# A change to a kernel

A Trainium2 kernel in raw Bass. Each change is traced through the code before it is run; then its result is given, and at the end why.

## The inputs

From the reference program:

~~~python
kernel_name = 'mk_adaln_ffn_d2_seqx_r8_8e9ffb'
~~~

The reference program's inputs, by name, type and shape:

~~~text
x: float32 [128, 32, 128]
cond_8: float32 [128, 8]
L0_cond_W_base: float32 [128, 128]
L0_cond_b_base: float32 [128]
L0_cond_As: float32 [8, 16, 128]
L0_cond_Bs: float32 [8, 128, 16]
L0_ffn_kernel: bfloat16 [128, 128]
L0_ffn_input_scale: float32 [1]
L0_ffn_kernel_scale: float32 [1]
L0_ffn_bias: bfloat16 [128]
L1_cond_weight: float32 [8, 128, 128]
L1_cond_mask: float32 [128, 128]
L1_cond_bias: float32 [128]
L1_ffn_ln1_g: float32 [128]
L1_ffn_ln1_b: float32 [128]
L1_ffn_ln2_g: float32 [128]
L1_ffn_ln2_b: float32 [128]
L1_ffn_wq: float32 [128, 128]
L1_ffn_bq: float32 [128]
L1_ffn_wk: float32 [128, 128]
L1_ffn_bk: float32 [128]
L1_ffn_wv: float32 [128, 128]
L1_ffn_bv: float32 [128]
L1_ffn_wo: float32 [128, 128]
L1_ffn_bo: float32 [128]
L1_ffn_gate_w: float32 [128, 8]
L1_ffn_gate_b: float32 [8]
L1_ffn_w1: float32 [8, 128, 512]
L1_ffn_b1: float32 [8, 512]
L1_ffn_w2: float32 [8, 512, 128]
L1_ffn_b2: float32 [8, 128]
~~~

## The kernel

This version passes the check below. Parts that the changes do not touch are left out, as marked.

~~~python
from contextlib import ExitStack
import numpy as np
import concourse.bass as bass
from concourse import mybir
F32 = mybir.dt.float32
BF16 = mybir.dt.bfloat16
U32 = mybir.dt.uint32
ALU = mybir.AluOpType
ACT = mybir.ActivationFunctionType
AX = mybir.AxisListType
P = 128
B, S, H = 128, 32, 128
N_TOK = B * S
# ... lines 14 to 17 left out
E, F = 8, 512
EPS = 1e-5
CHUNK = 512
NC = N_TOK // CHUNK
CB = CHUNK // S
NG = CHUNK // P
GB = P // S
HQ = 4
NI = H // 32
FB = F // P
# ... lines 28 to 39 stand in the diff
    [("lora_a", H), ("w_base", H), ("lora_b", H), ("lora_w", B), ("b_base", 1), ("s_in", 1), ("s_k", 1)],
    [("mask_o", 16), ("y_rep", B), ("mix_w", G * H), ("mix_mask", G * H)],
# ... lines 42 to 48 stand in the diff
def build(nc, x_t, packs, w1, kernel8, bias8, out):
    ctx = ExitStack()
    with ctx:
        def sb(name, shape, dt=F32):
            return ctx.enter_context(nc.sbuf_tensor(name, shape, dt))
        names = """in0 in1 in2 in3 in8 consts mix_masked setup setup2 bias8_out bias_mm x_in0 x_in1
            h_mm hs u_mm u_out uv uvs pow2 guard gv q8 y_mm y_out yb2 x1 ybd wb_mm wb_out
# ... lines 56 to 63 stand in the diff
                return
            eng.wait_ge(sem[name], value)
        def wait_turn(eng, name, s, u, turns):
            wait(eng, f"{name}{u}", (16 // turns) * (s - u) + 16)
# ... lines 68 to 70 left out
        col = {}
# ... lines 72 to 89 left out
        upper_b = sb("upper_b", [P, P], BF16)
        pad = sb("pad", [P, ROW])
        base = sb("base", [P, 2, E])
# ... lines 93 to 119 left out
        hn_t = sb("hn_t", [P, CHUNK])
# ... lines 121 to 132 left out
        o_t = sb("o_t", [P, NG, GB, S])
# ... lines 134 to 138 left out
        hn2_t = sb("hn2_t", [P, CHUNK])
        lg = sb("lg", [P, NG, E])
        lmax = sb("lmax", [P, NG])
        oh = sb("oh", [P, NG, E])
        oh_b = sb("oh_b", [P, NG, E], BF16)
        pos = sb("pos", [P, NG, E])
        slot_f = sb("slot_f", [P, NG])
# ... lines 146 to 158 stand in the diff
        mid = [sb(f"mid{n}", [P, FB, P]) for n in range(2)]
        res = [sb(f"res{n}", [P, H]) for n in range(4)]
        ob = [sb(f"ob{n}", [P, H]) for n in range(4)]
        id_u = [sb(f"id_u{n}", [P, 1], U32) for n in range(4)]
        so = ctx.enter_context(nc.psum_tensor("so", [P, 4, 512], F32))
        dn = [ctx.enter_context(nc.psum_tensor(f"d{n}", [P, 512], F32)) for n in range(4)]
        routed = nc.dram_tensor("routed", [(E + 1) * REGION, ROW], F32).ap()
        def groups(ap):
# ... lines 167 to 172 stand in the diff
            done = sem["setup"]
# ... lines 174 to 202 left out
        def setup2_dve(dve):
            done = sem["setup2"]
            dve.wait_ge(sem["in2"], 16)
            dve.tensor_scalar(bv_b[:, :], ones_b[:, :], col["bv"], None, ALU.mult).then_inc(done, 1)
            dve.tensor_scalar(bk_mask[:, :], col["mask_h"], col["bk"], None, ALU.mult).then_inc(done, 1)
            dve.tensor_copy(upper_b[:, :], col["upper"]).then_inc(done, 1)
# ... lines 209 to 371 stand in the diff
                wait(pool, "fin", s - 3)
                wait(pool, f"stored{u}", 4 * (s - u))
# ... lines 374 to 391 stand in the diff
            if between:
                between(eng)
# ... lines 394 to 403 left out
        def _(sp):
# ... lines 405 to 407 left out
            def iteration(a, n, j, m, p):
                if a is not None:
                    wait(sp, "x1", a - 1)
                    sp.dma_start(xb[:, p, :], x_t[:, bass.ds(a * CHUNK, CHUNK)]).then_inc(sem[f"x_in{p}"], 16)
# ... lines 412 to 422 stand in the diff
                    mm = pe.matmul(dn[MIX_BANK[k]][:, u * 256:(u + 1) * 256], col["mix_w"][:, blk * P:(blk + 1) * P],
                                   ybd[:, :, :].rearrange("p o b -> p (o b)"), start=True, stop=True)
                mm.then_inc(sem["wb_mm"], 1)
# ... lines 426 to 444 left out
            def iteration(a, n, j, m, p):
# ... lines 446 to 457 left out
                if m is not None:
# ... lines 459 to 464 stand in the diff
                    mm.then_inc(sem["wo_mm"], 1)
                if j is not None:
                    wait(pe, "o_t", j)
                    wait(pe, "q_out", j + 1)
# ... lines 469 to 474 stand in the diff
                    if m is not None:
                        wait(pe, "o_t", m + 1)
# ... lines 477 to 491 left out
                if m is not None:
                    wait(pe, "hn2", NG * (m + 1))
                    wait(pe, "xp", m + 1)
                    for g in range(NG):
                        mm = pe.transpose(dn[3][:, g * P:(g + 1) * P], rows[:, g, 0:H], col["ident"])
# ... lines 497 to 502 stand in the diff
                    wait(pe, "wb_out", 4 * a + 1)
                    mix(a, 2)
                    if m is not None:
                        wait(pe, "hn2_t", m + 1)
                    elif n is not None:
                        wait(pe, "v_out", n)
                    else:
                        pe.wait_ge(sem["setup2"], 5)
                    mix(a, 3)
                if m is not None:
                    wait(pe, "hn2_t", m + 1)
# ... lines 514 to 529 stand in the diff
                    wait(pe, "y_out", a if a is not None else NC)
                    for g in range(NG):
                        mm = pe.transpose(dn[2][:, g * P:(g + 1) * P], hn[:, g * P:(g + 1) * P], col["ident"])
# ... lines 533 to 535 left out
                if n is not None:
# ... lines 537 to 540 left out
                    for g in range(NG):
                        mm = pe.transpose(dn[3][:, g * P:(g + 1) * P], x1[:, q, g * P:(g + 1) * P], col["ident"])
                    mm.then_inc(sem["x1_tr"], 1)
                    wait(pe, "hn_t", n + 1)
# ... lines 545 to 557 stand in the diff
                    if m is not None:
                        wait(pe, "slot", 5 * m + 2)
                    pe.matmul(dn[0][:, :], col["wq"], hn_t[:, :], start=True, stop=True).then_inc(sem["qkv_mm"], 1)
# ... lines 561 to 570 left out
                if n is not None:
                    wait(pe, "x1_tok", n + 1)
                    for g in range(NG):
                        mm = pe.matmul(dn[3][:, g * P:(g + 1) * P], hn_t[:, g * P:(g + 1) * P], col["wv"],
                                       start=True, stop=True)
                    mm.then_inc(sem["qkv_mm"], 1)
# ... lines 577 to 591 stand in the diff
                    act.activation(pr[:, i, :], pr[:, i, :], ACT.Exp, scale=float(D) ** -0.5).then_inc(sem["sexp"], 1)
# ... lines 593 to 598 left out
            def iteration(a, n, j, m, p):
                q = 1 - p
                if a is not None:
# ... lines 602 to 607 left out
                    wait(act, "gv", a)
# ... lines 609 to 614 stand in the diff
                    for g in range(NG):
                        act.activation(rows[:, g, 0:H], xp[:, g * P:(g + 1) * P], ACT.Identity,
                                       bias=nmr2[:, g:g + 1], scale=rs2[:, 1, g:g + 1]).then_inc(sem["hn2"], 1)
                if j is not None:
                    exponentials(j, range(1, 2))
                if a is not None:
# ... lines 621 to 626 stand in the diff
                    act.activation(hn2_t[:, :], dn[3][:, :], ACT.Identity, bias=col["ln2_b"],
# ... lines 628 to 633 stand in the diff
                    wait(act, "nmr1", n + 1)
# ... lines 635 to 662 left out
                if a is not None:
                    wait(act, "y_mm", a + 1)
                    wait(act, "yb2", a)
                    act.activation(yb[:, :], dn[2][:, :], ACT.Copy, scale=s_out[:, 0:1]).then_inc(sem["y_out"], 1)
                if j is not None:
                    wait(act, "pv_mm", j + 1)
# ... lines 669 to 674 stand in the diff
                    act.activation(v[:, :, :], groups(dn[3][:, :]), ACT.Copy).then_inc(sem["v_out"], 1)
            def between(act):
                act.wait_ge(sem["setup2"], 5)
            act.wait_ge(sem["in8"], 32)
# ... lines 679 to 688 stand in the diff
                wait(dve, signal, 2 * NG * count + NG)
                hold(dve, "held_dve")
                for g in range(NG):
# ... lines 692 to 698 stand in the diff
                wait(dve, "pick", 6 * m + 2)
                dve.tensor_tensor(oh[:, :, :], lg[:, :, :], lmax[:, :].unsqueeze(2).to_broadcast([P, NG, E]),
# ... lines 701 to 707 left out
                dve.tensor_tensor(oh_b[:, :, :], lg[:, :, :], lmax[:, :].unsqueeze(2).to_broadcast([P, NG, E]),
                                  ALU.is_equal).then_inc(sem["pick"], 1)
# ... lines 710 to 718 stand in the diff
                wait(dve, "slot", 5 * m + 3)
                dve.tensor_reduce(slot_f[:, :], pos[:, :, :], AX.X, ALU.add).then_inc(sem["slot"], 1)
                wait(dve, "slot", 5 * m + 4)
                wait(dve, "scattered", 16 * NG * m)
                dve.tensor_copy(slot[:, :], slot_f[:, :]).then_inc(sem["slot"], 1)
# ... lines 724 to 743 left out
            def iteration(a, n, j, m, p):
# ... lines 745 to 755 left out
                if m is not None:
                    other_head(m, 3)
                    wait(dve, "diag", 3 * (m + 1))
                    wait(dve, "rt_mm", m + 1)
# ... lines 760 to 766 stand in the diff
                    wait(dve, "resid", m)
                    wait(dve, "hn2", NG * m)
                    dve.tensor_tensor(xp[:, :], dn[3][:, :], zb[:, q, :], ALU.add).then_inc(sem["xp"], 1)
                    wait(dve, "xp", m + 1)
                    norm(bn2, mv2, lambda g: xp[:, g * P:(g + 1) * P], "ln2", m)
                if j is not None:
                    shifted(j, range(0, 1))
                if m is not None:
# ... lines 775 to 780 stand in the diff
# ... lines 781 to 798 left out
                if j is not None:
                    turned(j, 2)
# ... lines 801 to 806 stand in the diff
# ... lines 807 to 819 left out
                if a is not None:
                    wait(dve, "q8", 2 * a + 1)
                    wait(dve, "y_mm", a)
                    dve.scalar_tensor_tensor(q8[:, :], magic[:, :], 1.5 * 2.0 ** -6, gv[:, :], ALU.max,
# ... lines 824 to 829 stand in the diff
                    wait(dve, "y_out", a + 1)
                    wait(dve, "x1", a)
                    dve.tensor_scalar(yb2[:, :], yb[:, :], bias8f[:, 0:1], None, ALU.add).then_inc(sem["yb2"], 1)
                if j is not None:
# ... lines 834 to 841 stand in the diff
            pool.memset(pad[:, 0:2 * H], 0.0).then_inc(sem["consts"], 1)
            pool.memset(pad[:, 2 * H:ROW], PAD_ID).then_inc(sem["consts"], 1)
            pool.memset(ybd[:, :, :], 0.0).then_inc(sem["consts"], 1)
# ... lines 845 to 851 stand in the diff
                pool.tensor_scalar(dst[:, 0, :], mean_var[:, :, 1], EPS, 1.0, ALU.add, ALU.mult).then_inc(sem[signal], 1)
                wait(pool, signal, 2 * count + 1)
                pool.tensor_tensor(dst[:, 1, :], dst[:, 0, :], minus_half[:, :], ALU.pow).then_inc(sem[signal], 1)
            def iteration(a, n, j, m, p):
# ... lines 856 to 873 left out
                                       ALU.add).then_inc(sem["resid"], 1)
# ... lines 875 to 896 left out
                if n is not None:
                    wait(pool, "z", n + 1)
                    wait(pool, "xp", n - 1)
# ... lines 900 to 905 stand in the diff
                    wait(pool, "slot", 5 * (m + 1))
# ... lines 907 to 910 left out
                                                rows[:, g, :], None).then_inc(sem["scattered"], 16)
                if a is not None:
                    wait(pool, "yb2", a + 1)
# ... lines 914 to 920 stand in the diff
        "ident": np.eye(P),
        "mask_o": (p[:, None] // G == np.arange(16)),
        "mask_h": (p[:, None] % 32 // D == np.arange(HQ)),
        "upper": (p[:, None] < p[None, :]),
        "ids": p[:, None] + P * np.arange(N_TOK // P),
        "region": np.broadcast_to(REGION * np.arange(E), (P, E)),
# ... lines 927 to 933 stand in the diff
# ... lines 934 to 977 left out
~~~

## The check

Each version is built for the chip and then run in the instruction-level simulator with its race detector on. The run must end, and the outputs must be finite and agree with the reference within bounds. A version can fail by a data race, a semaphore race, a deadlock, NaN or inf, wrong values, a read of memory that it has not written, or a refusal by the build. The simulator fills memory that was never written with NaN and refuses most reads of bytes that still belong to an earlier tile.

## Change 1, to the kernel above

~~~diff
--- before.py
+++ after.py
@@ -28,12 +28,17 @@
 ROW = 2 * H + 1
 REGION = N_TOK + P
 NT = (N_TOK + E * (P - 1)) // P
-NF = -(-NT // 4)
+SNAP = 6
+NT1 = SNAP * (CHUNK // P) - (E - 1)
+NT2 = NT - NT1
+NF1, NF2 = -(-NT1 // 4), -(-NT2 // 4)
+NEARLY = 2
 PAD_ID = 65536.0
 FP8_MAX_IN = 464.0
 F32_MAX = 3.4028234e38
 MIX_BANK = (1, 2, 1, 3)
-SCHED_STEPS = 20
+FIRST_STEPS, FIRST_PAIR = 20, 15
+SECOND_STEPS, SECOND_PAIR = 20, 15
 SETUP_STEPS = 13
 W1_WIDTH = F + FB + H
 PACK = [
@@ -42,7 +47,7 @@
     [("ident", P), ("wq", H), ("wk", H), ("wv", H), ("wo", H), ("gate_w", E), ("ln1_g", 1), ("ln1_b", 1),
      ("ln2_g", 1), ("ln2_b", 1), ("bq", 1), ("bk", 1), ("mask_h", HQ), ("mix_bias", H), ("bv", 1), ("bo", H),
      ("gate_b", E), ("upper", P), ("ids", N_TOK // P), ("region", E), ("rank8", E), ("tile_no", 1),
-     ("tile_at", 1), ("expert_no", E), ("octal", 4 * NF)],
+     ("tile_at", 1), ("expert_no", E), ("octal", 4 * NF2)],
     [("w2", E * F)],
 ]
 WIDTH = [sum(w for _, w in part) for part in PACK]
@@ -56,8 +61,8 @@
             z_mm x1_tr x1_tok z ln1 rstd1 nmr1 hn hn_tr hn_t qkv_mm q_out kx_out v_out zb
             s_mm smax ssub sexp st sums rsum recip rcx pv_mm rt_mm diag0 diag o_t
             wo_mm xp ln2 rstd2 nmr2 hn2 resid tr2 hn2_t gate_mm pick rank_mm ids slot scattered
-            sched pads rows_in0 rows_in1 rows_in2 rows_in3 w1_in0 w1_in1 w1_in2 w1_in3 t_tr t_xt mid_mm relu_a relu_v out_mm
-            tiles_tr res fin stored0 stored1 stored2 stored3 held_pe held_dve held_pool""".split()
+            sched1 sched2 pads rows_in0 rows_in1 rows_in2 rows_in3 w1_in0 w1_in1 w1_in2 w1_in3 t_tr t_xt mid_mm relu_a relu_v out_mm
+            tiles_tr1 tiles_tr2 res fin stored0 stored1 stored2 stored3 held_pe held_dve held_pool""".split()
         sem = {n: ctx.enter_context(nc.semaphore(n)) for n in names}
         def wait(eng, name, value):
             if isinstance(value, int) and value <= 0:
@@ -146,13 +151,15 @@
         slot = sb("slot", [P, NG], U32)
         sched = {n: sb(f"sched_{n}", shape) for n, shape in dict(
             n=[P, E], c0=[P, 2 * E], c1=[P, 2 * E], c2=[P, 2 * E], c3=[P, 2 * E], off=[P, E], le=[P, E],
-            none=[P, 1], of=[P, 2, E], pair=[P, 2], octal=[1, 4 * NF], fours=[1, NF + 1],
-            eights=[1, NF]).items()}
+            none=[P, 1], of=[P, 2, E], pair=[P, 2], octal=[1, 4 * NF2], fours=[1, NF2 + 1], fours1=[1, NF1 + 1],
+            eights=[1, NF2], taken=[P, E + 1], took=[P, E], region2=[P, E]).items()}
         sched["in"] = sb("sched_in", [P, E])
         count_u = sb("count_u", [P, E], U32)
         pad_row = sb("pad_row", [1, E], U32)
-        rows_u = sb("rows_u", [1, NT], U32)
-        eights_u = sb("eights_u", [1, NF], U32)
+        rows1_u = sb("rows1_u", [1, NT1], U32)
+        rows2_u = sb("rows2_u", [1, NT2], U32)
+        eights1_u = sb("eights1_u", [1, NF1], U32)
+        eights2_u = sb("eights2_u", [1, NF2], U32)
         rin = [sb(f"rin{n}", [P, ROW]) for n in range(4)]
         xt = [sb(f"xt{n}", [P, P]) for n in range(2)]
         w1s = [sb(f"w1s{n}", [P, W1_WIDTH]) for n in range(4)]
@@ -167,6 +174,10 @@
             return ap.rearrange("p (g n) -> p g n", g=NG)
         def over_groups(ap):
             return ap.unsqueeze(1).to_broadcast([P, NG, ap.shape[1]])
+        def gates(m):
+            return dn[3] if isinstance(m, int) and m >= NC - 2 else dn[0]
+        def turned_back(j):
+            return dn[3] if isinstance(j, int) and j == NC - 1 else dn[1]
         def heads_out(h):
             return so[:, :, :].rearrange("p b (g h s) -> p (b g) h s", g=NG, h=HQ)[:, :, h, :]
         def setup_dve(dve):
@@ -209,163 +220,213 @@
             dve.tensor_copy(base[:, 0, :], col["region"]).then_inc(done, 1)
             dve.wait_ge(sem["bias_mm"], 1)
             dve.tensor_tensor(bo2[:, :], dn[3][:, 0:H], col["bo"], ALU.add).then_inc(done, 1)
-        def tiles(step):
-            for t in range(NT):
-                step(t, t % 4)
         def expert_words(eng):
             words = {}
-            def expert(t):
-                n = t // 8
-                if n not in words:
-                    words[n] = eng.value_load(eights_u[0:1, 2 * n:2 * n + 1], min_val=0, max_val=2 ** 24 - 1)
-                return (words[n] >> (3 * (t % 8))) & 7
+            def expert(s):
+                table, n, k = (eights1_u, s // 8, s % 8) if s < NT1 else (eights2_u, (s - NT1) // 8, (s - NT1) % 8)
+                if (s < NT1, n) not in words:
+                    words[s < NT1, n] = eng.value_load(table[0:1, 2 * n:2 * n + 1], min_val=0, max_val=2 ** 24 - 1)
+                return (words[s < NT1, n] >> (3 * k)) & 7
             return expert
-        def last(s, ahead):
-            return s + ahead >= NT
+        def side(s):
+            return 0 if s < NEARLY else (s - NEARLY + 1) % 2
+        def before(s):
+            return s - 1 if s <= NEARLY - 1 else s - 2 if s > NEARLY else -1
+        def bank_mid(s, k):
+            n = 0 if k < 3 else 2
+            return dn[n][:, (k % 3) * P:(k % 3 + 1) * P] if side(s) == 0 else so[:, n, (k % 3) * P:(k % 3 + 1) * P]
+        def bank_turn(s):
+            return dn[1][:, 0:P] if side(s) == 0 else so[:, 1, 0:P]
+        def bank_out(s):
+            n = 2 if s < NT1 else 3
+            return dn[n][:, P:P + H] if side(s) == 0 else so[:, n, P:P + H]
+        def ends(s):
+            return s in (NT1 - 1, NT - 1)
         def pad_rows(eng, experts):
-            eng.wait_ge(sem["consts"], 9)
-            eng.wait_ge(sem["sched"], 1)
+            eng.wait_ge(sem["consts"], 10)
+            eng.wait_ge(sem["sched2"], 1)
             for e in experts:
                 row = eng.value_load(pad_row[0:1, e:e + 1], min_val=0, max_val=E * REGION)
                 eng.dma_start(routed[bass.ds(row, P), :], pad[:, :]).then_inc(sem["pads"], 16)
         def moe_sp(sp):
-            pad_rows(sp, range(0, E // 2))
-            sp.wait_ge(sem["sched"], SCHED_STEPS - 4)
-            sp.wait_ge(sem["pads"], 16 * (E + 1))
-            sp.wait_ge(sem["scattered"], 16 * NG * NC)
             expert = expert_words(sp)
-            def step(s, u):
-                row = sp.value_load(rows_u[0:1, s:s + 1], min_val=0, max_val=E * REGION)
+            def load(s):
+                u = s % 4
+                table, n = (rows1_u, s) if s < NT1 else (rows2_u, s - NT1)
+                row = sp.value_load(table[0:1, n:n + 1], min_val=0, max_val=E * REGION)
                 wait(sp, "res", 2 * (s - 3))
                 sp.dma_start(rin[u][:, :], routed[bass.ds(row, P), :]).then_inc(sem[f"rows_in{u}"], 16)
                 wait(sp, "mid_mm", s - 3)
                 wait(sp, "relu_a", 3 * (s - 3))
                 wait(sp, "relu_v", s - 3)
                 sp.dma_start(w1s[u][:, :], w1[bass.ds(expert(s) * P, P), :]).then_inc(sem[f"w1_in{u}"], 16)
-            sp.wait_ge(sem["sched"], SCHED_STEPS)
-            tiles(step)
+            sp.wait_ge(sem["sched1"], FIRST_STEPS)
+            sp.wait_ge(sem["scattered"], 16 * NG * SNAP)
+            for s in range(NT1):
+                load(s)
+            pad_rows(sp, range(0, E // 2))
+            sp.wait_ge(sem["sched2"], SECOND_STEPS)
+            sp.wait_ge(sem["pads"], 16 * (E + 1))
+            sp.wait_ge(sem["scattered"], 16 * NG * NC)
+            for s in range(NT1, NT):
+                load(s)
         def moe_pe(pe):
-            def turn(s, u):
-                wait_turn(pe, "rows_in", s, u, 4)
-                wait(pe, "t_xt", s - 1)
-                pe.transpose(dn[u % 2][:, 0:P], rin[u][:, 0:H], col["ident"]).then_inc(sem["t_tr"], 1)
-            def hidden(s, u):
+            expert = expert_words(pe)
+            def turn(s):
+                wait_turn(pe, "rows_in", s, s % 4, 4)
+                if s == 0:
+                    wait(pe, "o_t", NC - 1)
+                if s == NEARLY:
+                    wait(pe, "o_t", NC)
+                wait(pe, "t_xt", before(s) + 1)
+                pe.transpose(bank_turn(s), rin[s % 4][:, 0:H], col["ident"]).then_inc(sem["t_tr"], 1)
+            def hidden(s):
+                wait_turn(pe, "w1_in", s, s % 4, 4)
+                if s == 0:
+                    wait(pe, "slot", 5 * (NC - 2))
+                    wait(pe, "q_out", NC)
+                    wait(pe, "sched1", FIRST_STEPS)
+                if s == NEARLY:
+                    wait(pe, "o_t", NC)
                 wait(pe, "t_xt", s + 1)
-                wait_turn(pe, "w1_in", s, u, 4)
-                wait(pe, "relu_a", 3 * (s - 1))
-                wait(pe, "relu_v", s - 1)
+                wait(pe, "relu_a", 3 * (before(s) + 1))
                 for k in range(FB):
-                    mm = pe.matmul(so[:, 2 * (k // 3) + u % 2, (k % 3) * P:(k % 3 + 1) * P],
-                                   w1s[u][:, k * P:(k + 1) * P], xt[u % 2][:, :], start=True, stop=True)
+                    if k == 3:
+                        wait(pe, "relu_v", before(s) + 1)
+                        wait(pe, "fin", before(s) + 1 if s < NT1 else NT1)
+                    mm = pe.matmul(bank_mid(s, k), w1s[s % 4][:, k * P:(k + 1) * P], xt[s % 2][:, :], start=True, stop=True)
                 mm.then_inc(sem["mid_mm"], 1)
-            def output(s, u, e):
+            def output(s):
+                e = expert(s)
                 wait(pe, "relu_a", 3 * (s + 1))
                 wait(pe, "relu_v", s + 1)
-                wait(pe, "fin", s - 1)
+                wait(pe, "fin", before(s) + 1)
+                if s == NT1:
+                    wait(pe, "slot", 5 * NC)
+                    wait(pe, "sched2", SECOND_STEPS)
                 for k in range(FB):
-                    mm = pe.matmul(dn[2 + u % 2][:, 0:H], mid[u % 2][:, k, :],
-                                   col["w2"][:, bass.ds(e * F + k * H, H)], start=(k == 0), stop=(k == FB - 1))
+                    mm = pe.matmul(bank_out(s), mid[s % 2][:, k, :], col["w2"][:, bass.ds(e * F + k * H, H)],
+                                   start=(k == 0), stop=(k == FB - 1))
                 mm.then_inc(sem["out_mm"], 1)
-            expert = expert_words(pe)
-            def step(s, u):
-                e = expert(s)
-                if not last(s, 1):
-                    hidden(s + 1, (u + 1) % 4)
-                if not last(s, 2):
-                    turn(s + 2, (u + 2) % 4)
-                output(s, u, e)
-            pe.wait_ge(sem["slot"], 5 * NC)
-            pe.wait_ge(sem["resid"], NC)
-            pe.wait_ge(sem["o_t"], NC)
-            pe.wait_ge(sem["hn2_t"], NC)
-            pe.wait_ge(sem["sched"], SCHED_STEPS - 5)
+            def step(s):
+                if not ends(s):
+                    hidden(s + 1)
+                    if not ends(s + 1):
+                        turn(s + 2)
+                output(s)
+            return turn, hidden, output, step
+        def pairs_pe(pe, bank, name):
             for k in range(2):
-                mm = pe.transpose(dn[0][0:1, k * P:(k + 1) * P], sched["pair"][:, k:k + 1], col["ident"])
-            mm.then_inc(sem["tiles_tr"], 1)
-            pe.wait_ge(sem["sched"], SCHED_STEPS)
-            pe.wait_ge(sem["in3"], 16)
-            turn(0, 0)
-            hidden(0, 0)
-            turn(1, 1)
-            tiles(step)
+                mm = pe.transpose(bank[0:1, k * P:(k + 1) * P], sched["pair"][:, k:k + 1], col["ident"])
+            mm.then_inc(sem[name], 1)
         def moe_act(act):
-            def normed(s, u):
+            def normed(s):
                 wait(act, "t_tr", s + 1)
                 wait(act, "mid_mm", s - 1)
-                act.activation(xt[u % 2][:, :], dn[u % 2][:, 0:P], ACT.Identity, bias=col["ln2_b"],
+                act.activation(xt[s % 2][:, :], bank_turn(s), ACT.Identity, bias=col["ln2_b"],
                                scale=col["ln2_g"]).then_inc(sem["t_xt"], 1)
-            def relu(s, u):
+            def relu(s):
                 wait(act, "mid_mm", s + 1)
                 wait(act, "out_mm", s - 1)
                 for k in range(3):
-                    act.activation(mid[u % 2][:, k, :], so[:, u % 2, k * P:(k + 1) * P], ACT.Relu,
-                                   bias=w1s[u][:, F + k:F + k + 1]).then_inc(sem["relu_a"], 1)
-            def step(s, u):
-                if not last(s, 2):
-                    normed(s + 2, (u + 2) % 4)
-                if not last(s, 1):
-                    relu(s + 1, (u + 1) % 4)
-            pad_rows(act, range(E // 2, E))
-            normed(0, 0)
-            normed(1, 1)
-            relu(0, 0)
-            tiles(step)
-        def moe_dve(dve):
-            count = [0]
-            def link(ins, ends=True):
-                count[0] += 1
-                ins.then_inc(sem["sched"], 1)
-                if ends:
-                    dve.wait_ge(sem["sched"], count[0])
+                    act.activation(mid[s % 2][:, k, :], bank_mid(s, k), ACT.Relu,
+                                   bias=w1s[s % 4][:, F + k:F + k + 1]).then_inc(sem["relu_a"], 1)
+            def step(s):
+                if not ends(s):
+                    if not ends(s + 1):
+                        normed(s + 2)
+                    relu(s + 1)
+            return normed, relu, step
+        def tables_dve(dve):
             t = sched
             tile_no, tile_at = col["tile_no"], col["tile_at"]
-            before, after = t["c3"][:, E - 1:2 * E - 1], t["c3"][:, E:2 * E]
-            dve.wait_ge(sem["slot"], 5 * NC)
-            dve.wait_ge(sem["consts"], 9)
-            link(dve.tensor_copy(pad_row[:, :], base[0:1, 0, :]), False)
-            link(dve.tensor_tensor(t["n"][:, :], base[:, 0, :], col["region"], ALU.subtract))
-            link(dve.tensor_scalar(count_u[:, :], t["n"][:, :], 1.0 / P, (P - 1) / P - 0.5 + 0.5 / P, ALU.mult, ALU.add))
-            link(dve.tensor_copy(t["c0"][:, E:2 * E], count_u[:, :]))
-            for n in range(3):
-                a, b = t[f"c{n}"], t[f"c{n + 1}"]
-                link(dve.tensor_tensor(b[:, E:2 * E], a[:, E:2 * E], a[:, E - 2 ** n:2 * E - 2 ** n], ALU.add))
-            link(dve.scalar_tensor_tensor(t["off"][:, :], before, -float(P), col["region"], ALU.mult, ALU.add), False)
-            link(dve.tensor_scalar(t["none"][:, :], after[:, E - 1:E], tile_no, float(E * REGION), ALU.is_le,
-                                   ALU.mult), False)
-            link(dve.tensor_scalar(t["le"][:, :], before, tile_no, None, ALU.is_le))
-            link(dve.scalar_tensor_tensor(t["in"][:, :], after, tile_no, t["le"][:, :], ALU.is_gt, ALU.mult))
-            link(dve.scalar_tensor_tensor(t["of"][:, 0, :], t["off"][:, :], tile_at, t["in"][:, :], ALU.add,
-                                          ALU.mult), False)
-            link(dve.tensor_tensor(t["of"][:, 1, :], t["in"][:, :], col["expert_no"], ALU.mult))
-            link(dve.tensor_reduce(t["pair"][:, :], t["of"][:, :, :], AX.X, ALU.add))
-            link(dve.tensor_tensor(t["pair"][:, 0:1], t["pair"][:, 0:1], t["none"][:, :], ALU.add))
-            dve.wait_ge(sem["tiles_tr"], 1)
-            link(dve.tensor_copy(rows_u[:, :], dn[0][0:1, 0:NT]), False)
-            link(dve.tensor_tensor(t["octal"][:, :], dn[0][0:1, P:P + 4 * NF], col["octal"][0:1, :], ALU.mult))
-            link(dve.tensor_reduce(t["fours"][:, 0:NF], t["octal"][:, :].rearrange("p (i k) -> p i k", k=4), AX.X,
-                                   ALU.add))
-            link(dve.scalar_tensor_tensor(t["eights"][:, :], t["fours"][:, 1:NF + 1], 8.0 ** 4,
-                                          t["fours"][:, 0:NF], ALU.mult, ALU.add))
-            link(dve.tensor_copy(eights_u[:, :], t["eights"][:, :]))
-            assert count[0] == SCHED_STEPS
-            def relu(s, u):
+            front, back = t["c3"][:, E - 1:2 * E - 1], t["c3"][:, E:2 * E]
+            def linker(name):
+                count = [0]
+                def link(ins, ends=True):
+                    count[0] += 1
+                    ins.then_inc(sem[name], 1)
+                    if ends:
+                        dve.wait_ge(sem[name], count[0])
+                return link, count
+            def running(link):
+                for n in range(3):
+                    a, b = t[f"c{n}"], t[f"c{n + 1}"]
+                    link(dve.tensor_tensor(b[:, E:2 * E], a[:, E:2 * E], a[:, E - 2 ** n:2 * E - 2 ** n], ALU.add))
+            def located(link, region):
+                link(dve.scalar_tensor_tensor(t["off"][:, :], front, -float(P), region, ALU.mult, ALU.add), False)
+                link(dve.tensor_scalar(t["le"][:, :], front, tile_no, None, ALU.is_le))
+                link(dve.scalar_tensor_tensor(t["in"][:, :], back, tile_no, t["le"][:, :], ALU.is_gt, ALU.mult))
+                link(dve.scalar_tensor_tensor(t["of"][:, 0, :], t["off"][:, :], tile_at, t["in"][:, :], ALU.add,
+                                              ALU.mult), False)
+                link(dve.tensor_tensor(t["of"][:, 1, :], t["in"][:, :], col["expert_no"], ALU.mult))
+                link(dve.tensor_reduce(t["pair"][:, :], t["of"][:, :, :], AX.X, ALU.add))
+            def packed(link, bank, rows_u, eights_u, fours, nt, nf):
+                link(dve.tensor_copy(rows_u[:, :], bank[0:1, 0:nt]), False)
+                link(dve.tensor_tensor(t["octal"][:, 0:4 * nf], bank[0:1, P:P + 4 * nf], col["octal"][0:1, 0:4 * nf],
+                                       ALU.mult))
+                link(dve.tensor_reduce(fours[:, 0:nf], t["octal"][:, 0:4 * nf].rearrange("p (i k) -> p i k", k=4),
+                                       AX.X, ALU.add))
+                link(dve.scalar_tensor_tensor(t["eights"][:, 0:nf], fours[:, 1:nf + 1], 8.0 ** 4, fours[:, 0:nf],
+                                              ALU.mult, ALU.add))
+                link(dve.tensor_copy(eights_u[:, :], t["eights"][:, 0:nf]))
+            link1, count1 = linker("sched1")
+            link2, count2 = linker("sched2")
+            def first_a():
+                dve.wait_ge(sem["consts"], 10)
+                wait(dve, "slot", 5 * SNAP)
+                link1(dve.tensor_tensor(t["n"][:, :], base[:, 0, :], col["region"], ALU.subtract))
+                link1(dve.tensor_scalar(count_u[:, :], t["n"][:, :], 1.0 / P, 1.0 / P + 0.5 - 0.5 / P, ALU.mult,
+                                        ALU.add))
+                link1(dve.tensor_scalar(t["c0"][:, E:2 * E], count_u[:, :], -1.0, None, ALU.add))
+                running(link1)
+                located(link1, col["region"])
+                link1(dve.tensor_scalar(t["taken"][:, :], t["c3"][:, E - 1:2 * E], float(NT1), None, ALU.min))
+                link1(dve.tensor_tensor(t["took"][:, :], t["taken"][:, 1:E + 1], t["taken"][:, 0:E], ALU.subtract))
+                link1(dve.scalar_tensor_tensor(t["region2"][:, :], t["took"][:, :], float(P), col["region"], ALU.mult,
+                                               ALU.add))
+                assert count1[0] == FIRST_PAIR, count1
+            def first_b():
+                wait(dve, "tiles_tr1", 1)
+                packed(link1, dn[2], rows1_u, eights1_u, t["fours1"], NT1, NF1)
+                assert count1[0] == FIRST_STEPS, count1
+            def second():
+                wait(dve, "slot", 5 * NC)
+                link2(dve.tensor_copy(pad_row[:, :], base[0:1, 0, :]), False)
+                link2(dve.tensor_tensor(t["n"][:, :], base[:, 0, :], t["region2"][:, :], ALU.subtract))
+                link2(dve.tensor_scalar(count_u[:, :], t["n"][:, :], 1.0 / P, (P - 1) / P - 0.5 + 0.5 / P, ALU.mult,
+                                        ALU.add))
+                link2(dve.tensor_copy(t["c0"][:, E:2 * E], count_u[:, :]))
+                running(link2)
+                link2(dve.tensor_scalar(t["none"][:, :], back[:, E - 1:E], tile_no, float(E * REGION), ALU.is_le,
+                                        ALU.mult), False)
+                located(link2, t["region2"][:, :])
+                link2(dve.tensor_tensor(t["pair"][:, 0:1], t["pair"][:, 0:1], t["none"][:, :], ALU.add))
+                assert count2[0] == SECOND_PAIR, count2
+                wait(dve, "tiles_tr2", 1)
+                packed(link2, dn[3], rows2_u, eights2_u, t["fours"], NT2, NF2)
+                assert count2[0] == SECOND_STEPS, count2
+            return first_a, first_b, second
+        def moe_dve(dve):
+            def relu(s):
                 wait(dve, "mid_mm", s + 1)
                 wait(dve, "out_mm", s - 1)
-                dve.tensor_scalar(mid[u % 2][:, 3, :], so[:, 2 + u % 2, 0:P], w1s[u][:, F + 3:F + 4], 0.0,
+                dve.tensor_scalar(mid[s % 2][:, 3, :], bank_mid(s, 3), w1s[s % 4][:, F + 3:F + 4], 0.0,
                                   ALU.add, ALU.max).then_inc(sem["relu_v"], 1)
-            def finish(s, u):
+            def finish(s):
+                u = s % 4
                 wait(dve, f"stored{u}", 4 * (s - u))
                 wait(dve, "res", 2 * s + 1)
                 wait(dve, "out_mm", s + 1)
-                dve.tensor_tensor(ob[u][:, :], dn[2 + u % 2][:, 0:H], res[u][:, :], ALU.add).then_inc(sem["fin"], 1)
-            def step(s, u):
-                if not last(s, 1):
-                    relu(s + 1, (u + 1) % 4)
-                finish(s, u)
-            relu(0, 0)
-            tiles(step)
+                dve.tensor_tensor(ob[u][:, :], bank_out(s), res[u][:, :], ALU.add).then_inc(sem["fin"], 1)
+            def step(s):
+                if not ends(s):
+                    relu(s + 1)
+                finish(s)
+            return relu, finish, step
         def moe_pool(pool):
-            def residual(s, u):
+            def residual(s):
+                u = s % 4
                 wait_turn(pool, "rows_in", s, u, 4)
                 wait(pool, "t_tr", s + 1)
                 wait_turn(pool, "w1_in", s, u, 4)
@@ -374,18 +435,18 @@
                 hold(pool, "held_pool")
                 pool.tensor_tensor(res[u][:, :], rin[u][:, H:2 * H], w1s[u][:, F + FB:], ALU.add).then_inc(sem["res"], 1)
                 pool.tensor_copy(id_u[u][:, :], rin[u][:, 2 * H:ROW]).then_inc(sem["res"], 1)
-            def step(s, u):
-                if not last(s, 1):
-                    residual(s + 1, (u + 1) % 4)
+            def store(s):
+                u = s % 4
                 wait(pool, "res", 2 * (s + 1))
                 wait(pool, "fin", s + 1)
                 hold(pool, "held_pool")
                 pool.indirect_dma_start(out, bass.IndirectOffsetOnAxis(id_u[u][:, 0:1], 0), ob[u][:, :], None,
                                         bounds_check=N_TOK - 1, oob_is_err=False).then_inc(sem[f"stored{u}"], 16)
-            residual(0, 0)
-            tiles(step)
-            for u in range(4):
-                pool.wait_ge(sem[f"stored{u}"], 16 * ((NT - u + 3) // 4))
+            def step(s):
+                if not ends(s):
+                    residual(s + 1)
+                store(s)
+            return residual, store, step
         block = ctx.enter_context(nc.Block())
         def run(eng, iteration, between=None):
             iteration(0, None, None, None, 0)
@@ -412,11 +473,14 @@
                 if isinstance(a, int) and a < 3:
                     sp.dma_start(pk[a + 1][:, :], packs[a + 1]).then_inc(sem[f"in{a + 1}"], 16)
             run(sp, iteration)
-            sp.wait_ge(sem["consts"], 9)
+            sp.wait_ge(sem["consts"], 10)
             sp.dma_start(routed[E * REGION:E * REGION + P, :], pad[:, :]).then_inc(sem["pads"], 16)
             moe_sp(sp)
         @block.tensor
         def _(pe):
+            turn, hidden, output, step = moe_pe(pe)
+            def late(m):
+                return isinstance(m, int) and m >= NC - 2
             def mix(a, k):
                 for u in range(2):
                     blk = 2 * k + u
@@ -459,6 +523,8 @@
                     wait(pe, "o_t", m + 1)
                     wait(pe, "v_out", m + 2 if not isinstance(m, int) else min(m + 2, NC))
                     wait(pe, "hn2_t", m)
+                    if isinstance(m, int) and m == NC - 1:
+                        wait(pe, "slot", 5 * m)
                     for g in range(NG):
                         mm = pe.matmul(dn[3][:, g * P:(g + 1) * P], o_t[:, g, :, :].rearrange("p b s -> p (b s)"),
                                        col["wo"], start=True, stop=True)
@@ -469,6 +535,18 @@
                     wait(pe, "kx_out", HQ * (j + 1))
                     hold(pe, "held_pe")
                     scores(range(0, 2))
+                if late(m) and m == NC - 2:
+                    wait(pe, "hn_t", NC)
+                    wait(pe, "y_out", NC)
+                    wait(pe, "sched1", FIRST_PAIR)
+                    pairs_pe(pe, dn[2], "tiles_tr1")
+                if late(m) and m == NC - 1:
+                    turn(2)
+                    output(1)
+                    hidden(2)
+                    turn(3)
+                    step(2)
+                    step(3)
                 if a is not None:
                     wait(pe, "ybd", a + 1)
                     wait(pe, "wb_out", 4 * a)
@@ -497,6 +575,8 @@
                     mm.then_inc(sem["tr2"], 1)
                 if j is not None:
                     scores(range(3, NI))
+                if late(m) and m == NC - 2:
+                    turn(0)
                 if a is not None:
                     wait(pe, "u_out", a + 1)
                     mix(a, 1)
@@ -514,16 +594,20 @@
                     if n is not None:
                         wait(pe, "z", n + 1)
                     else:
-                        wait(pe, "q_out", NC)
                         wait(pe, "slot", 5 * m)
                     for g in range(NG):
-                        mm = pe.matmul(dn[0][:, g * E:(g + 1) * E], hn2_t[:, g * P:(g + 1) * P], col["gate_w"],
+                        mm = pe.matmul(gates(m)[:, g * E:(g + 1) * E], hn2_t[:, g * P:(g + 1) * P], col["gate_w"],
                                        start=True, stop=True)
                     mm.then_inc(sem["gate_mm"], 1)
                 if j is not None:
+                    if late(m) and m == NC - 2:
+                        hidden(0)
+                        turn(1)
                     wait(pe, "st", NI * (j + 1))
                     hold(pe, "held_pe")
                     values(range(0, 1))
+                if late(m) and m == NC - 1:
+                    step(4)
                 if n is not None:
                     wait(pe, "hn", NG * (n + 1))
                     wait(pe, "wb_out", 4 * a + 2 if a is not None else 4 * NC)
@@ -545,13 +629,16 @@
                     pe.matmul(dn[1][:, :], col["wk"], hn_t[:, :], start=True, stop=True).then_inc(sem["qkv_mm"], 1)
                 if m is not None:
                     wait(pe, "pick", 6 * (m + 1))
-                    pe.matmul(dn[0][:, 64:64 + NG * E], upper_b[:, :], oh_b[:, :, :].rearrange("p g e -> p (g e)"),
+                    pe.matmul(gates(m)[:, 64:64 + NG * E], upper_b[:, :], oh_b[:, :, :].rearrange("p g e -> p (g e)"),
                               start=True, stop=False, skip_group_check=True)
                     for g in range(NG):
-                        mm = pe.matmul(dn[0][:, 64 + (g + 1) * E:64 + (NG + 1) * E].rearrange("p (g e) -> p g e", e=E),
+                        mm = pe.matmul(gates(m)[:, 64 + (g + 1) * E:64 + (NG + 1) * E].rearrange("p (g e) -> p g e", e=E),
                                        ones_b[:, :], oh_b[:, g, :].unsqueeze(1).to_broadcast([P, NG - g, E]),
                                        start=False, stop=(g == NG - 1), skip_group_check=True)
                     mm.then_inc(sem["rank_mm"], 1)
+                if late(m) and m == NC - 2:
+                    pe.wait_ge(sem["in3"], 16)
+                    output(0)
                 if j is not None:
                     values(range(2, 3))
                 if n is not None:
@@ -577,15 +664,28 @@
                 if j is not None:
                     wait(pe, "rcx", j + 1)
                     wait(pe, "kx_out", HQ * (n + 1) if n is not None else HQ * NC)
-                    for g in range(NG):
-                        mm = pe.transpose(dn[1][:, g * P:(g + 1) * P],
+                    if isinstance(j, int) and j == NC - 1:
+                        wait(pe, "slot", 5 * (NC - 1))
+                    for g in range(NG):
+                        mm = pe.transpose(turned_back(j)[:, g * P:(g + 1) * P],
                                           rc[:, g * NH:(g + 1) * NH, :].rearrange("p h d -> p (h d)"), col["ident"])
                     mm.then_inc(sem["rt_mm"], 1)
+                if late(m) and m == NC - 2:
+                    hidden(1)
             pe.wait_ge(sem["in0"], 16)
             run(pe, iteration)
-            moe_pe(pe)
+            for s in range(5, NT1):
+                step(s)
+            wait(pe, "sched2", SECOND_PAIR)
+            pairs_pe(pe, dn[3], "tiles_tr2")
+            turn(NT1)
+            hidden(NT1)
+            turn(NT1 + 1)
+            for s in range(NT1, NT):
+                step(s)
         @block.scalar
         def _(act):
+            normed, relu, step = moe_act(act)
             def exponentials(j, blocks):
                 for i in blocks:
                     wait(act, "ssub", NI * j + i + 1)
@@ -609,6 +709,12 @@
                     act.activation(uvs[:, :], ub[:, :], ACT.Copy, scale=r_in20[:, 0:1]).then_inc(sem["uvs"], 1)
                 if j is not None:
                     exponentials(j, range(0, 1))
+                last = isinstance(m, int) and m == NC - 1
+                if last:
+                    normed(2)
+                    relu(2)
+                    normed(3)
+                    step(2)
                 if m is not None:
                     wait(act, "nmr2", m + 1)
                     wait(act, "scattered", 16 * NG * m)
@@ -621,6 +727,8 @@
                     mix_out(a, 0)
                 if j is not None:
                     exponentials(j, range(2, 3))
+                if last:
+                    step(3)
                 if m is not None:
                     wait(act, "tr2", m + 1)
                     wait(act, "gate_mm", m)
@@ -628,6 +736,10 @@
                                    scale=col["ln2_g"]).then_inc(sem["hn2_t"], 1)
                 if j is not None:
                     exponentials(j, range(3, NI))
+                if isinstance(m, int) and m == NC - 2:
+                    normed(0)
+                    relu(0)
+                    normed(1)
                 if a is not None:
                     mix_out(a, 1)
                 if n is not None:
@@ -669,6 +781,8 @@
                     wait(act, "o_t", j)
                     act.activation(acc[:, :, :], heads_out(0), ACT.Copy,
                                    scale=col["mask_h"][:, 0:1]).then_inc(sem["diag0"], 1)
+                if isinstance(m, int) and m == NC - 2:
+                    relu(1)
                 if n is not None:
                     wait(act, "qkv_mm", 3 * n + 3)
                     wait(act, "pv_mm", n)
@@ -679,10 +793,21 @@
             act.activation(bias8f[:, :], bias8_in[:, :], ACT.Copy).then_inc(sem["bias8_out"], 1)
             act.wait_ge(sem["setup"], 6)
             run(act, iteration, between)
-            moe_act(act)
+            for s in range(4, 9):
+                step(s)
+            pad_rows(act, range(E // 2, E))
+            for s in range(9, NT1):
+                step(s)
+            normed(NT1)
+            normed(NT1 + 1)
+            relu(NT1)
+            for s in range(NT1, NT):
+                step(s)
         @block.vector
         def _(dve):
             setup_dve(dve)
+            first_a, first_b, second = tables_dve(dve)
+            relu, finish, step = moe_dve(dve)
             def norm(stats, mean_var, src, signal, count):
                 for g in range(NG):
                     dve.bn_stats(stats[:, g, :], src(g)).then_inc(sem[signal], 1)
@@ -692,7 +817,7 @@
                     dve.bn_aggr(mean_var[:, g, :], stats[:, g, :]).then_inc(sem[signal], 1)
             def pick(m):
                 wait(dve, "gate_mm", m + 1)
-                dve.tensor_tensor(lg[:, :, :], dn[0][:, 0:NG * E].rearrange("p (g e) -> p g e", e=E),
+                dve.tensor_tensor(lg[:, :, :], gates(m)[:, 0:NG * E].rearrange("p (g e) -> p g e", e=E),
                                   over_groups(col["gate_b"]), ALU.add).then_inc(sem["pick"], 1)
                 wait(dve, "pick", 6 * m + 1)
                 dve.tensor_reduce(lmax[:, :], lg[:, :, :], AX.X, ALU.max).then_inc(sem["pick"], 1)
@@ -710,9 +835,9 @@
             def place(m, p):
                 q = 1 - p
                 wait(dve, "rank_mm", m + 1)
-                dve.tensor_tensor(pos[:, :, :], dn[0][:, 64:64 + NG * E].rearrange("p (g e) -> p g e", e=E),
+                dve.tensor_tensor(pos[:, :, :], gates(m)[:, 64:64 + NG * E].rearrange("p (g e) -> p g e", e=E),
                                   over_groups(base[:, q, :]), ALU.add).then_inc(sem["slot"], 1)
-                dve.tensor_tensor(base[:, p, :], dn[0][:, 64 + NG * E:64 + (NG + 1) * E], base[:, q, :],
+                dve.tensor_tensor(base[:, p, :], gates(m)[:, 64 + NG * E:64 + (NG + 1) * E], base[:, q, :],
                                   ALU.add).then_inc(sem["slot"], 1)
                 wait(dve, "slot", 5 * m + 2)
                 dve.tensor_tensor(pos[:, :, :], pos[:, :, :], oh_b[:, :, :], ALU.mult).then_inc(sem["slot"], 1)
@@ -760,7 +885,7 @@
                     wait(dve, "wo_mm", m)
                     dve.tensor_tensor(o_t[:, :, :, :].rearrange("p g b s -> p b g s"),
                                       acc[:, :, :].rearrange("p (b g) s -> p b g s", b=GB),
-                                      dn[1][:, :].rearrange("p (g b s) -> p b g s", g=NG, b=GB),
+                                      turned_back(m)[:, :].rearrange("p (g b s) -> p b g s", g=NG, b=GB),
                                       ALU.mult).then_inc(sem["o_t"], 1)
                     wait(dve, "wo_mm", m + 1)
                     wait(dve, "zb", m + 1)
@@ -775,6 +900,14 @@
                     wait(dve, "rstd2", 2 * (m + 1))
                     dve.scalar_tensor_tensor(nmr2[:, :], mv2[:, :, 0], -1.0, rs2[:, 1, :], ALU.mult,
                                              ALU.mult).then_inc(sem["nmr2"], 1)
+                early, last = (isinstance(m, int) and m == k for k in (NC - 2, NC - 1))
+                if early:
+                    first_b()
+                if last:
+                    finish(1)
+                    relu(2)
+                    step(2)
+                    step(3)
                 if j is not None:
                     shifted(j, range(1, 2))
                 if n is not None:
@@ -801,6 +934,10 @@
                     turned(j, 3)
                 if m is not None:
                     pick(m)
+                if early:
+                    relu(0)
+                if last:
+                    step(4)
                 if a is not None:
                     wait(dve, "uv", a + 1)
                     dve.tensor_scalar(magic[:, :].bitcast(U32), uv[:, :].bitcast(U32), 0x7F800000, 0x00400000,
@@ -824,6 +961,8 @@
                                              ALU.subtract).then_inc(sem["q8"], 1)
                 if m is not None:
                     place(m, p)
+                if early:
+                    finish(0)
                 if a is not None:
                     if isinstance(a, int) and a == 0:
                         dve.wait_ge(sem["bias8_out"], 1)
@@ -834,8 +973,19 @@
                     wait(dve, "diag0", j + 1)
                     other_head(j, 1)
                     other_head(j, 2)
+                if isinstance(m, int) and m == SNAP - 1:
+                    first_a()
+                if early:
+                    relu(1)
             run(dve, iteration)
-            moe_dve(dve)
+            step(5)
+            step(6)
+            second()
+            for s in range(7, NT1):
+                step(s)
+            relu(NT1)
+            for s in range(NT1, NT):
+                step(s)
         @block.gpsimd
         def _(pool):
             pool.memset(minus_half[:, :], -0.5).then_inc(sem["consts"], 1)
@@ -845,7 +995,9 @@
             for n in range(4):
                 pool.memset(sched[f"c{n}"][:, :], 0.0).then_inc(sem["consts"], 1)
             pool.memset(sched["fours"][:, :], 0.0).then_inc(sem["consts"], 1)
-            pool.wait_ge(sem["consts"], 9)
+            pool.memset(sched["fours1"][:, :], 0.0).then_inc(sem["consts"], 1)
+            pool.wait_ge(sem["consts"], 10)
+            residual, store, step = moe_pool(pool)
             def rstd(dst, mean_var, signal, source, count):
                 wait(pool, source, 2 * NG * (count + 1))
                 hold(pool, "held_pool")
@@ -900,6 +1052,18 @@
                     pool.wait_ge(sem["setup2"], 5)
                     pool.tensor_tensor(groups(zb[:, q, :]), groups(z[:, :]), over_groups(bo2[:, :]),
                                        ALU.add).then_inc(sem["zb"], 1)
+                early, last = (isinstance(m, int) and m == k for k in (NC - 2, NC - 1))
+                if early:
+                    residual(0)
+                    residual(1)
+                if last:
+                    store(0)
+                    residual(2)
+                    store(1)
+                    residual(3)
+                    store(2)
+                    step(3)
+                    step(4)
                 if m is not None:
                     wait(pool, "ids", m + 1)
                     wait(pool, "resid", m + 1)
@@ -914,7 +1078,13 @@
                     wait(pool, "x1_tr", a - 1)
                     pool.tensor_tensor(x1[:, p, :], xb[:, p, :], yb2[:, :], ALU.add).then_inc(sem["x1"], 1)
             run(pool, iteration)
-            moe_pool(pool)
+            for s in range(5, NT1):
+                step(s)
+            residual(NT1)
+            for s in range(NT1, NT):
+                step(s)
+            for u in range(4):
+                pool.wait_ge(sem[f"stored{u}"], 16 * ((NT - u + 3) // 4))
 def shape_constants():
     p = np.arange(P)
     c = {
@@ -927,7 +1097,7 @@
         "rank8": np.broadcast_to(E - np.arange(E), (P, E)),
         "tile_no": p[:, None],
         "tile_at": P * p[:, None],
-        "octal": np.broadcast_to(8 ** (np.arange(4 * NF) % 4), (P, 4 * NF)),
+        "octal": np.broadcast_to(8 ** (np.arange(4 * NF2) % 4), (P, 4 * NF2)),
         "expert_no": np.broadcast_to(np.arange(E), (P, E)),
     }
     return {k: np.ascontiguousarray(x, np.float32) for k, x in c.items()}
~~~

### Trace

1. The diff, in order.
 - Constants: `SNAP = 6`, `NT1`, `NT2`, `NF1`, `NF2`, `NEARLY`, and step counts 20/15 twice; `octal` narrows.
 - Semaphores: `sched` splits into `sched1`/`sched2`, `tiles_tr` into `tiles_tr1`/`tiles_tr2`.
 - SBUF: new `fours1`, `taken`, `took`, `region2`, and two sets of row and expert tables.
 - Helpers: `gates` and `turned_back` move late work to `dn[3]`; `side`, `bank_mid`, `bank_turn`, `bank_out` choose MoE banks in `dn` and `so`.
 - The MoE functions of PE, ACT, DVE and Pool return steps instead of running all of them; `tables_dve` has `first_a`, `first_b`, `second`.
 - SP loads tiles 0..NT1-1, then pads, then the rest.
 - PE, ACT, DVE and Pool interleave MoE steps into the iterations with m = NC-2 and NC-1, with tails after `run`.
 - `consts` goes from 9 to 10 with the `fours1` memset.

2. Sizes. NC = 4096/512 = 8. NT = (4096 + 1016)//128 = 39. NT1 = 6·4 − 7 = 17, NT2 = 22, NF1 = 5, NF2 = 6. Are 17 full tiles certain after 3072 tokens? Full tiles number at least (3072 − 8·127)/128 = 16.06, hence 17. `fours1` is [1, 6] and `packed` reads `fours[:, 1:6]`; element 5 comes from the new memset. `fours` is [1, 7] and is memset too. The added space is a few hundred bytes per partition.

3. Link counts. `first_a`: subtract, scale, minus one (3), `running` (6), `located` with six links (12), then `taken`, `took`, `region2` (15). This equals `FIRST_PAIR`. `packed` adds 5, giving 20. `second`: four links, 7 after `running`, 8 with `none`, 14 after `located`, 15 with the `pair` add, 20 after `packed`. The asserts hold.

4. Rounding in `first_a`: n/128 + 0.5 + 0.5/128. At n = 128k this is k + 0.504, and at 128k + 127 it is k + 1.496; rounding to nearest gives k + 1 for both, and the next link subtracts 1. That is the floor. `taken` has nine columns from `c3[:, E-1:2E]`, whose first is a memset zero, so every operand has a writer.

5. Does the snapshot see the right `base`? The passing code reads `base[:, 0, :]` after m = 7, and m = 5 has the same parity. `first_a` runs on DVE after `place(5)`, with `wait(dve, "slot", 30)`; `place(7)`, the next writer of that half, is later on DVE and behind linked waits. Closed.

6. Late banks, m = 6. Does `dn[3]` collide? The gate matmul waits for `hn2_t`, the rank matmul for `pick`, and the j = 7 turn-back waits `slot` 35, which is `place(6)` finished. The m = 7 `wo` matmul waits `o_t` 8, after DVE read the turn-back. `pairs_pe` on `dn[2]` waits `hn_t` 8 and `y_out` 8. `hidden(0)` on `dn[0]` and `dn[2]` waits `slot` 30, `q_out` 8 and `sched1` 20. `turn(0)` on `dn[1]` waits `o_t` 7. These close by their own lines.

7. Sides: tiles 0 and 1 use side 0, 2 uses side 1, 3 side 0, 4 side 1. `before` gives −1, 0, −1, 1, 2. For s = 3, `hidden` waits `relu_a` 6, then before k = 3 `relu_v` 2 and `fin` 2, so the shared `dn[2]` is free of DVE reads. Closed.

8. Order in the m = 6 iteration. PE: `pairs_pe`, `turn(0)`, gate, `hidden(0)`, `turn(1)`, `values(0)`, rank, `output(0)`, `hidden(1)`. DVE: `first_b`, `pick`, `relu(0)`, `place`, `finish(0)`, `relu(1)`. ACT: `normed(0)`, `relu(0)`, `normed(1)`, later `relu(1)`. `first_b` waits `tiles_tr1`; PE issues that behind `sched1` 15 from the earlier `first_a`, so it is met. `hidden(1)` needs `fin` 1, which follows `output(0)`. Parts of Pool's iteration are left out; nothing printed blocks here.

9. Order in the m = 7 iteration. PE: `turn(2)`, `output(1)`, `hidden(2)`, `turn(3)`, `step(2)`, `step(3)`, later `step(4)`. DVE: `finish(1)`, `relu(2)`, `step(2)`, `step(3)`, and `step(4)` after `pick`. `hidden(4)` wants `fin` 3 and DVE's `step(2)` supplies it. Pool's `store(4)` wants `fin` 5 from DVE's `step(4)`, which stands before `place(7)`, so the scatter of m = 7 is not blocked. This iteration closes.

10. Tails. PE: `for s in range(5, NT1): step(s)`, then `wait(pe, "sched2", SECOND_PAIR)`, then `pairs_pe(pe, dn[3], "tiles_tr2")`. DVE: `step(5)`, `step(6)`, `second()`, then `for s in range(7, NT1): step(s)`. Inside `second()` stands `wait(dve, "tiles_tr2", 1)`, ahead of `packed`. Can PE reach `pairs_pe` while DVE stands there?

11. When DVE enters `second()`, `step(5)` has given `relu(6)` and `finish(5)`, and `step(6)` has given `relu(7)` and `finish(6)`. Thus `relu_v` = 8 and `fin` = 7. The first 15 links need only `slot` 40, from DVE's own `place(7)`, so `sched2` reaches 15 and DVE then waits on `tiles_tr2`.

12. PE's side. `step(7)`: `hidden(8)` waits `relu_v` 7 and `fin` `before(8)+1` = 7, both met; `output(7)` waits `relu_v` 8 and `fin` `before(7)+1` = 6, met. `step(8)`: `hidden(9)` waits `relu_v` `before(9)+1` = 8, met, and at k = 3 `fin` 8. The eighth `fin` comes from `finish(7)`, in DVE's `step(7)`, placed after `second()`. Even without it, `output(8)` would want `relu_v` 9 from `relu(8)`, in the same DVE step.

13. Is there another way out? `tiles_tr2` is incremented only by `pairs_pe` with that name, called once, after PE's `step(16)`. `wait` skips only values ≤ 0, so 1 is a real wait. Each engine has its own instruction stream, and the Trainium skill says VectorE's queue is strict FIFO and TensorE pulls only weight loads ahead, with matmuls in program order. DVE's later `finish(7)` cannot overtake its wait, and PE's transposes cannot overtake `hidden(9)`. No other engine raises `fin` or `relu_v`.

14. The cycle is therefore closed: DVE waits for `tiles_tr2` from PE, and PE stands in `hidden(9)` for `fin` 8 from DVE. ACT, Pool and SP run dry behind them. It depends on no data and no timing, since both counts are static. Early banks, tables and counts hold on the printed lines; the forecast is that the run stalls around tile 8 and never ends.

Verdict before the run: it deadlocks (chance of passing: 3 in 100).

### Result

The version deadlocked.

~~~text
DeadlockException: Deadlock detected!
simulate(): machine quiescent with 14 timeline(s) still parked — deadlock:
  Core 0: PE waits for DVE, DVE waits for PE.
  The program has branches, so an instruction said to be still to come may never run.
  Core 0: PE is stuck at I-3180 (Matmult, kernel.py:297): fin (Sem194) is 7 and must be >= 8. DVE I-6531 (TensorTensor, kernel.py:421) would add 1, but comes 8 instructions after I-6516, where DVE is stuck; 31 more instructions would add to it.
  Core 0: DVE is stuck at I-6516 (TensorCopy, kernel.py:365): tiles_tr2 (Sem192) is 0 and must be >= 1. PE I-3596 (Matmult, kernel.py:320) would add 1, but comes 161 instructions after I-3180, where PE is stuck.
  Core 0: ACT is stuck at I-5209 (EventSemaphore, just before kernel.py:326): t_tr (Sem185) is 10 and must be >= 11. PE I-3183 (Matmult, kernel.py:282) would add 1, but comes 2 instructions after I-3180, where PE is
~~~

## Trying a fix

Steps 10 to 14 found this: PE's `hidden(9)` with `fin` 7 of 8, and DVE inside `second()` with `tiles_tr2` 0 of 1. PE must issue `pairs_pe` before it needs `finish(7)`; after `step(7)` is its latest place, and `second()` stays early.

~~~diff
--- before.py
+++ after.py
@@ -675,8 +675,10 @@
             pe.wait_ge(sem["in0"], 16)
             run(pe, iteration)
-            for s in range(5, NT1):
+            for s in range(5, 8):
                 step(s)
             wait(pe, "sched2", SECOND_PAIR)
             pairs_pe(pe, dn[3], "tiles_tr2")
+            for s in range(8, NT1):
+                step(s)
             turn(NT1)
             hidden(NT1)
~~~

PE's `step(7)` wants only `relu_v` 8 and `fin` 7, which DVE gives before `second()`. Then `sched2` 15 and `tiles_tr2` 1 come in turn. `dn[3]` is idle meanwhile: outputs below `NT1` go to `dn[2]` or `so`, and `output(NT1)` waits for `sched2` 20. No count or space changes. The risk is the second set of tiles, which the stalled run never reached; its printed waits appear to close. Chance of passing: 86 in 100.

The patched version passed the check.

The run confirms that the program now ends with right values, though the patched version was not run on a chip. The patch cures the fault: `pairs_pe` moves to after `step(7)`, and the early `second()` is kept. PE gives up running on into `step(8)` until the first 15 links of the second table are done. "wants only" holds for DVE's signals alone: `step(7)` also waits on ACT, as for `relu_a` 24. "must" holds while `second()` stays whole and in its place; by the printed waits, moving its `tiles_tr2` wait and `packed` behind DVE's loop to `NT1`, with `pairs_pe` left behind PE's loop, is another order that closes (not run).

## Why change 1 failed

The deciding rule is that each engine's waits block in program order and their counts are fixed, so an answering instruction must stand ahead of every wait that needs an instruction behind the asker's wait. Before the change PE transposed the pairs before its first `turn`, and DVE built the whole table before its first `relu`. The Trainium skill's "Debugging Trainium Hangs" names unsatisfiable waits as a cause, so a chip would hang too (not run).

The trace in hindsight. The cause was reached rightly, in steps 10 to 13.

One side remark is false as a net count: only the newly declared tensors, taken alone, come to that (324 bytes). Step 2, "The added space is a few hundred bytes per partition": old `NF` was 10, so `octal` shrinks from 40 to 24 words, `fours` from 11 to 7 and `eights` from 10 to 6; the net over these declarations is 124 + 4 − 96 = 32 bytes, and the `octal` column of the packed constants narrows by another 16 words (64 bytes).

Step 8 rested partly on left-out Pool lines; the first run settles that doubt and bears out that the iteration of step 9 closes, since PE and DVE both got past the two interleaved iterations. The patched version's pass bears out the second set of tiles, which the first run never reached.

To carry over. When a change inserts a wait for a partner engine, such as the one in this table build, between pipeline steps on one engine, count how many steps the partner can complete from what was already signalled, and check that the partner's answering instruction stands within that count.
